# A change to a kernel

A Trainium2 kernel in Tile. Each change is traced through the code before it is run; then its result is given, and at the end why.

## The inputs

From the reference program:

~~~python
kernel_name = 'mk_macaron_d1_jaxref_r4_37a46c'
_drawn_inputs = setup_inputs
def setup_inputs(seed: int=0):
    np.random.seed(seed)
    _w = jnp.asarray
    def _L0_attn_setup():
        import jax, jax.numpy as jnp
        import numpy as np
        H = 16
        def _split_heads(t):
            B, N, D = t.shape
            return t.reshape(B, N, H, D // H).transpose(0, 2, 1, 3)
        key = jax.random.key(seed)
        ks = jax.random.split(key, 9)
        B, N, D = (4, 1024, 256)
        mk = lambda k, shape: jax.random.normal(k, shape, dtype=jnp.float32) * 0.02
        return {'x': jax.random.normal(ks[0], (B, N, D), dtype=jnp.float32), 'Wq': mk(ks[1], (D, D)), 'bq': mk(ks[2], (D,)), 'Wk': mk(ks[3], (D, D)), 'bk': mk(ks[4], (D,)), 'Wv': mk(ks[5], (D, D)), 'bv': mk(ks[6], (D,)), 'Wo': mk(ks[7], (D, D)), 'bo': mk(ks[8], (D,))}
    _L0_attn_in = _L0_attn_setup()
    def _L0_ffn_setup():
        import jax, jax.numpy as jnp
        import numpy as np
        E = 8
        K = 2
        CF = 1.25
        key = jax.random.key(seed)
        kx, kr, kg, ku, kd = jax.random.split(key, 5)
        D, F = (256, 1024)
        x = jax.random.normal(kx, (4, 512, D), dtype=jnp.float32)
        router_w = 0.02 * jax.random.normal(kr, (E, D), dtype=jnp.float32)
        wg = jax.random.normal(kg, (E, D, F), dtype=jnp.float32) / np.sqrt(D)
        wu = jax.random.normal(ku, (E, D, F), dtype=jnp.float32) / np.sqrt(D)
        wd = jax.random.normal(kd, (E, F, D), dtype=jnp.float32) / np.sqrt(F)
        return {'x': x, 'router_w': router_w, 'wg': wg, 'wu': wu, 'wd': wd}
    _L0_ffn_in = _L0_ffn_setup()
    _d = {'L0_attn_x': _L0_attn_in['x'], 'L0_attn_Wq': _L0_attn_in['Wq'], 'L0_attn_bq': _L0_attn_in['bq'], 'L0_attn_Wk': _L0_attn_in['Wk'], 'L0_attn_bk': _L0_attn_in['bk'], 'L0_attn_Wv': _L0_attn_in['Wv'], 'L0_attn_bv': _L0_attn_in['bv'], 'L0_attn_Wo': _L0_attn_in['Wo'], 'L0_attn_bo': _L0_attn_in['bo'], 'L0_ffn_router_w': _L0_ffn_in['router_w'], 'L0_ffn_wg': _L0_ffn_in['wg'], 'L0_ffn_wu': _L0_ffn_in['wu'], 'L0_ffn_wd': _L0_ffn_in['wd']}
    _x0 = _d['L0_attn_x']
    _d['L0_attn_x'] = jax.random.normal(jax.random.fold_in(jax.random.key(seed), 1), (4, 2048, 256), dtype=_x0.dtype)
    del _x0
    return _d
def setup_inputs(seed=0):
    import zlib
    import numpy as np
    out = dict(_drawn_inputs(seed))
    spreads = {}
    factors = {'L0_attn_Wq': 26.057,
     'L0_attn_bq': 200.0,
     'L0_attn_Wv': 8.0,
     'L0_attn_bv': 5.917,
     'L0_attn_Wo': 6.276}
    for name, (base, spread) in spreads.items():
        noise = np.random.default_rng([zlib.crc32(name.encode()), seed]).standard_normal(out[name].shape)
        drawn = base * np.exp(spread * noise) if base else spread * noise
        out[name] = jnp.asarray(drawn.astype(out[name].dtype))
    for name, factor in factors.items():
        out[name] = (out[name] * factor).astype(out[name].dtype)
    return out
~~~

## The kernel

This version passes the check below. Parts that the changes do not touch are left out, as marked.

~~~python
from contextlib import ExitStack
from itertools import chain
import concourse.bass as bass
import concourse.tile as tile
from concourse import mybir
from concourse.masks import make_identity
from concourse._compat import with_exitstack
F32 = mybir.dt.float32
F16 = mybir.dt.float16
I16 = mybir.dt.int16
I32 = mybir.dt.int32
AF = mybir.ActivationFunctionType
ALU = mybir.AluOpType
AX = mybir.AxisListType
PSUM = bass.MemoryType.PSUM
DRAM = bass.MemoryType.DRAM
P = 128
# ... lines 18 to 37 left out
):
    nc = tc.nc
    B, N, D = x_in.shape
    E, _, F = wg.shape
    NJ = N // P
    T = B * NJ
    DC = D // P
    FC = F // P
    CAP = max(1, int(1.25 * B * N / E))
    ST = CAP // P
# ... lines 48 to 50 left out
    const = ctx.enter_context(tc.tile_pool(name="const", bufs=1))
# ... lines 52 to 62 left out
    GT = T // (P // E)
    ident = const.tile([P, P], F32, name="ident")
    make_identity(nc, ident)
    ones = const.tile([P, P], F32, name="ones")
    nc.gpsimd.memset(ones, 1.0)
    row_of_ones = ones[:, :1].to_broadcast([P, GT * P])
    before = const.tile([P, P], F32, name="before")
    nc.gpsimd.affine_select(
        out=before, in_=ones, compare_op=ALU.is_gt, fill=0.0, base=0, pattern=[[1, P]], channel_multiplier=-1
    )
    heads = const.tile([P, P], F32, name="heads")
    nc.gpsimd.affine_select(
        out=heads, in_=ones, compare_op=ALU.is_ge, fill=0.0, base=0,
        pattern=[[-16, P // 16], [0, 16]], channel_multiplier=1,
    )
    nc.gpsimd.affine_select(
        out=heads, in_=heads, compare_op=ALU.is_ge, fill=0.0, base=15,
        pattern=[[16, P // 16], [0, 16]], channel_multiplier=-1,
    )
    rev = const.tile([P, E], F32, name="rev")
    nc.gpsimd.iota(rev, pattern=[[-1, E]], base=E, channel_multiplier=0, allow_small_or_imprecise_dtypes=True)
    count = const.tile([P, P], I16, name="count")
    nc.gpsimd.iota(count, pattern=[[1, P]], base=0, channel_multiplier=0)
    counts = const.tile([P, P, TG], I16, name="counts")
    nc.gpsimd.iota(counts, pattern=[[1, P], [0, TG]], base=0, channel_multiplier=0)
    from_below = const.tile([P, P + 1], F32, name="from_below")
    nc.gpsimd.iota(
        from_below, pattern=[[1, P + 1]], base=-1, channel_multiplier=0, allow_small_or_imprecise_dtypes=True
    )
    row_in = const.tile([P, 1], F32, name="row_in")
    nc.gpsimd.iota(row_in, pattern=[[0, 1]], base=0, channel_multiplier=1, allow_small_or_imprecise_dtypes=True)
    row_of = const.tile([P, T], F16, name="row_of")
    nc.gpsimd.iota(row_of, pattern=[[P, T]], base=0, channel_multiplier=0, allow_small_or_imprecise_dtypes=True)
    group = const.tile([P, P], F16, name="group")
    nc.gpsimd.tensor_copy(group, heads)
    ahead = const.tile([P, P], F16, name="ahead")
    nc.gpsimd.tensor_tensor(ahead, heads, before, ALU.mult)
    PAIR = 2
    SEG = P // PAIR
    half_of = const.tile([P, P], F16, name="half_of")
    nc.gpsimd.memset(half_of, 1.0)
    nc.gpsimd.affine_select(
        out=half_of, in_=half_of, compare_op=ALU.is_ge, fill=0.0, base=0,
        pattern=[[-SEG, PAIR], [0, SEG]], channel_multiplier=1,
    )
    nc.gpsimd.affine_select(
# ... lines 109 to 124 stand in the diff
    nc.gpsimd.memset(half_nowhere, (-1.0 - NOWHERE) / SEG)
    signs_short = const.tile([P, 1], F32, name="signs_short")
    nc.gpsimd.memset(signs_short, B * N - 2.0 * CAP + 1.0)
    minus_half = const.tile([P, 1], F32, name="minus_half")
    nc.gpsimd.memset(minus_half, -0.5)
    a_half = const.tile([P, 1], F32, name="a_half")
    nc.gpsimd.memset(a_half, 0.5)
    cap_part = const.tile([P, 1], F16, name="cap_part")
    nc.gpsimd.memset(cap_part, CAP * E / float(P))
    nowhere_part = const.tile([P, 1], F16, name="nowhere_part")
    nc.gpsimd.memset(nowhere_part, (-1.0 - NOWHERE) * E / P)
    minus_group = const.tile([P, P], F16, name="minus_group")
# ... lines 137 to 142 stand in the diff
    shift = const.tile([P, T], F32, name="shift")
    slot_lo = const.tile([P, E, T], I16, name="slot_lo")
    slot_hi = const.tile([P, E, T], I16, name="slot_hi")
    behind_lo = const.tile([P, E, T], F32, name="behind_lo")
    key2 = const.tile([P, GT * P], F32, name="key2")
    thr = const.tile([P, 1], F32, name="thr")
    found = const.tile([P, 1], F32, name="found")
    verdict = const.tile([P, 1], F32, name="verdict")
    scratch = const.tile([P, 2, GT * P], F16, name="scratch")
    signs = const.tile([P, 1], F16, name="signs")
    def after(ins, others, why):
# ... lines 154 to 160 left out
    def stay_busy(ps, n, cols=BANK):
        for _ in range(n):
            nc.tensor.matmul(ps[:, :cols], ident, row_of_ones[:, :cols], start=True, stop=True)
    def spread(ap, shape):
        return ap.to_broadcast(shape)
    def deviation(var, n, pool, dst, scale=1.0):
        ve = pool.tile([P, NJ], F32, tag="ve", name="ve", bufs=4)
        nc.gpsimd.tensor_scalar(ve[:, :n], var, scale, EPS, ALU.mult, ALU.add)
        nc.gpsimd.tensor_tensor(dst, ve[:, :n], spread(minus_half, [P, n]), ALU.pow)
    def norm_of(st, ts, pool):
        n = ts.stop - ts.start
        me, mo, ve, vo = (st[:, ts, k] for k in (1, 4, 2, 5))
# ... lines 173 to 175 left out
        nc.vector.tensor_tensor(d, me, mo, ALU.subtract)
# ... lines 177 to 179 left out
        deviation(v, n, pool, rstd[:, ts], 1.0 / D)
        nc.gpsimd.tensor_tensor(s, me, mo, ALU.add)
        nc.gpsimd.tensor_scalar(s, s, -0.5, None, ALU.mult)
        nc.gpsimd.tensor_tensor(shift[:, ts], s, rstd[:, ts], ALU.mult)
    def choose(xw, w, w0, ts, pool):
        n = ts.stop - ts.start
        full = [P, n, E]
        def new(name):
            return pool.tile([P, max(n, NJ), E], F32, tag=name, name=name, bufs=2 if n < T else 1)[:, :n, :]
        def small(name):
            return pool.tile([P, max(n, NJ)], F32, tag=name, name=name, bufs=2 if n < T else 1)[:, :n]
        def tt(o, a, b, op):
            nc.vector.tensor_tensor(o, a, b, op)
        def stt(o, a, c, b, op0, op1):
            nc.vector.scalar_tensor_tensor(o, a, c, b, op0, op1)
        def tok(a):
            return spread(a.unsqueeze(2), full)
        revs = spread(rev.unsqueeze(1), full)
        ex, tmp, p0, p1 = new("ex"), new("tmp"), new("p0"), new("p1")
        mx, rs, b1, sm = small("mx"), small("rs"), small("b1"), small("sm")
        tt(ex, xw[:, ts, D : D + E], tok(rstd[:, ts]), ALU.mult)
        yield
        nc.vector.tensor_reduce(mx, ex, AX.X, ALU.max)
        tt(ex, ex, tok(mx), ALU.subtract)
        nc.scalar.activation(ex, ex, AF.Exp)
        yield
        stt(tmp, ex, 1.0, revs, ALU.is_equal, ALU.mult)
        nc.vector.tensor_reduce(mx, tmp, AX.X, ALU.max)
        yield
        tt(p0, tmp, tok(mx), ALU.is_equal)
        nc.vector.tensor_reduce(sm, ex, AX.X, ALU.add)
        yield
        stt(ex, p0, -2.0, ex, ALU.mult, ALU.add)
        nc.vector.reciprocal(rs, sm)
        yield
        nc.vector.tensor_reduce(b1, ex, AX.X, ALU.max)
        tt(tmp, ex, tok(b1), ALU.is_equal)
        yield
        tt(tmp, tmp, revs, ALU.mult)
        tt(b1, b1, rs, ALU.mult)
        yield
        nc.vector.tensor_reduce(mx, tmp, AX.X, ALU.max)
        stt(sm, rs, 1e-6, b1, ALU.add, ALU.add)
        yield
        tt(p1, tmp, tok(mx), ALU.is_equal)
        nc.vector.reciprocal(sm, sm)
        yield
        tt(p1, p1, ex, ALU.mult)
        tt(rs, rs, sm, ALU.mult)
        yield
# ... lines 230 to 236 stand in the diff
            nc.scalar.activation(factor, by_token, AF.Sign)
            nc.scalar.mul(halves, by_token, 0.5)
        else:
            nc.gpsimd.tensor_scalar(halves, by_token, 0.5, None, ALU.mult)
            nc.gpsimd.tensor_scalar(factor, by_token, 0.0, None, ALU.is_gt)
        nc.gpsimd.tensor_tensor(by, factor, tok(shift[:, ts]), ALU.mult)
        nc.gpsimd.tensor_tensor(factor, factor, tok(rstd[:, ts]), ALU.mult)
    def write_rows(xw, to, ts):
        nc.sync.dma_start(out=tiles_of(to)[:, ts, :], in_=xw[:, ts, :])
    class Rest:
        def __init__(self, w, pool, ppool, tag):
            self.w, self.left = w, self.steps()
# ... lines 249 to 251 left out
        def step(self):
            next(self.left, None)
        def bank(self, name):
            return self.ppool.tile([P, BANK], F32, tag=self.tag, name=name, bufs=1)
        def search(self, key, unit, bits=15):
            nc.vector.memset(thr, unit * (0.5 - (1 << (bits - 1))))
            for n in range(bits):
                with nc.allow_low_precision(reason="sums of at most 512 signs are exact in half floats"):
                    nc.scalar.activation(
                        scratch[:, 0, :], key, AF.Sign, bias=thr, scale=1.0, accum_out=signs
                    )
                yield
                ps = self.bank("many")
                nc.tensor.matmul(ps[:, :1], group, signs, start=True, stop=True)
                nc.scalar.activation(verdict, ps[:, :1], AF.Sign, bias=signs_short, scale=1.0)
                last = n == bits - 1
                nc.scalar.activation(
                    thr, verdict, AF.Identity, bias=thr, scale=-unit * (0.5 if last else float(1 << (bits - 2 - n)))
                )
            nc.scalar.mul(found, thr, -1.0)
        def steps(self):
            ps = self.ppool.tile([P, GT, P], F32, tag="turn", name="turn", bufs=1)
            by_group = self.w.rearrange("p e (g r) -> p r (e g)", r=GT)
            for r in range(GT):
# ... lines 276 to 285 stand in the diff
            yield
# ... lines 287 to 294 stand in the diff
            for k, sums in enumerate((
                ((group, cap_part), (minus_ahead, parts[:, 1:2]), (minus_group, parts[:, 0:1])),
                ((group, nowhere_part), (ahead, parts[:, 1:2]), (ahead, parts[:, 0:1])),
# ... lines 298 to 314 stand in the diff
            for r in range(GT):
                nc.tensor.transpose(ps[:, r, :], St[:, r * P : (r + 1) * P], ident)
            slot = tie.bitcast(I16)
            nc.vector.tensor_scalar(
# ... lines 319 to 324 stand in the diff
            )
            nc.vector.tensor_scalar(
                slot_lo.rearrange("p e t -> p (e t)")[:, rest], slot[:, rest], P - 1, None, ALU.bitwise_and
            )
            nc.scalar.activation(behind_lo[:, PAIR:, :], slot_lo[:, PAIR:, :], AF.Identity, bias=a_half, scale=-1.0)
            yield
    def route(w0, rest, pool, ppool, beside=iter(())):
        def new(name, dtype=F16):
# ... lines 333 to 361 stand in the diff
        cnt = ppool.tile([P, 2], F32, tag="cnt", name="all", bufs=2)
        for k, sums in enumerate((
            ((half_of, half_cap), (minus_half_ahead, parts[:, 1:2]), (minus_half_of, parts[:, 0:1])),
            ((half_of, half_nowhere), (half_ahead, parts[:, 1:2]), (half_ahead, parts[:, 0:1])),
        )):
            for n, (a, b) in enumerate(sums):
                nc.tensor.matmul(cnt[:, k : k + 1], a, b, start=(n == 0), stop=(n == 2))
        place, nums = new("place", F32), one("nums", n=2)
        need_t, off = (nums[:, k : k + 1] for k in range(2))
        nc.vector.tensor_tensor_scan(place, row_of_ones[:, :P], tie, 0.0, ALU.mult, ALU.add)
        rest.step()
        nc.vector.tensor_copy(nums, cnt)
        nc.vector.scalar_tensor_tensor(tie, place, need_t, tie, ALU.is_le, ALU.mult)
        nc.vector.tensor_tensor(above, above, tie, ALU.add)
        nc.vector.scalar_tensor_tensor(off, need_t, 0.0, off, ALU.min, ALU.add)
        nc.vector.tensor_tensor_scan(place, row_of_ones[:, :P], above, 0.0, ALU.mult, ALU.add)
        nc.vector.scalar_tensor_tensor(place, place, off, above, ALU.add, ALU.mult)
        ps = ppool.tile([P, P], F32, tag="cnt", name="back", bufs=2)
        nc.tensor.transpose(ps, place, ident)
        slot = new("slot", I16)
        nc.vector.tensor_scalar(slot, ps, float(NOWHERE), None, ALU.add)
        first = slice(0, PAIR)
        nc.vector.tensor_scalar(
            slot_hi[:, first, :].rearrange("p e t -> p (e t)"), slot, 7, None, ALU.logical_shift_right
        )
        nc.vector.tensor_scalar(slot_lo[:, first, :].rearrange("p e t -> p (e t)"), slot, P - 1, None, ALU.bitwise_and)
        rest.step()
        nc.scalar.activation(behind_lo[:, first, :], slot_lo[:, first, :], AF.Identity, bias=a_half, scale=-1.0)
    class RowList:
        def __init__(self, e, pool, ppool, waited_for=False):
# ... lines 392 to 394 left out
        def high(self):
            hi = self.pool.tile([P, T * HI], F16, tag="hi", name="hi", bufs=1)
            hv = self.pool.tile([P, 2 * T * HI], F16, tag="hv", name="hv", bufs=1)
            at = slot_hi[:, self.e, :]
            if self.waited_for:
                shape = [P, HI, T // TG, TG]
                nc.vector.tensor_tensor(
                    hi.rearrange("p (i g t) -> p i g t", g=T // TG, t=TG),
                    spread(counts[:, :HI, :].unsqueeze(2), shape),
                    spread(at.rearrange("p (g t) -> p g t", t=TG).unsqueeze(1), shape), ALU.is_equal,
                )
                hv = hv.rearrange("p (k i t) -> p k i t", k=2, t=T)
                shape, hi = [P, HI, T], hi.rearrange("p (i t) -> p i t", t=T)
                nc.scalar.mul(hv[:, 0, :, :], hi, row_in)
                nc.vector.tensor_tensor(hv[:, 1, :, :], hi, spread(row_of.unsqueeze(1), shape), ALU.mult)
                self.hv = hv.rearrange("p k i t -> p t k i")
            else:
                shape, hi = [P, T, HI], hi.rearrange("p (t i) -> p t i", i=HI)
                nc.vector.tensor_tensor(
                    hi, spread(count[:, :HI].unsqueeze(1), shape), spread(at.unsqueeze(2), shape), ALU.is_equal
# ... lines 415 to 417 left out
                nc.vector.tensor_tensor(self.hv[:, :, 1, :], hi, spread(row_of.unsqueeze(2), shape), ALU.mult)
        def begin(self):
            self.ps = self.ppool.tile([P, BANK], F32, tag="one", name="ix", bufs=1)[:, : self.cols]
        def low(self, g):
            lo = self.pool.tile([P, TG * (P + 1)], F16, tag="lo", name="lo", bufs=8)
            if self.waited_for:
                at = slot_lo[:, self.e, g * TG : (g + 1) * TG]
                lo = lo[:, : TG * P].rearrange("p (s t) -> p s t", t=TG)
                nc.vector.tensor_tensor(lo, counts, spread(at.unsqueeze(1), [P, P, TG]), ALU.is_equal)
# ... lines 427 to 432 left out
        def products(self, g):
            lo = self.lo.pop(g)
            for t in range(g * TG, (g + 1) * TG):
                q = slice(t % Q * 32, t % Q * 32 + 32)
                nc.tensor.matmul(
                    self.ps[q, :], self.hv[:, t, :, :], lo[:, t % TG, :],
                    start=(t < Q), stop=(t >= T - Q),
                )
        def sum(self):
            self.sums = self.pool.tile([P, P], F32, tag="sums", name="sums", bufs=1)
            if self.waited_for:
                nc.scalar.copy(self.sums, self.ps)
            else:
                to = self.pool.tile([P, P + 1], F32, tag="to", name="to", bufs=1)
                nc.scalar.mul(to, self.ps, 0.5)
                nc.vector.tensor_tensor(self.sums, to[:, 1:], to[:, :P], ALU.subtract)
        def end(self):
            self.ps = self.ppool.tile([P, BANK], F32, tag="one", name="ixT", bufs=1)[:, :P]
            nc.tensor.transpose(self.ps, self.sums, ident)
            ixf = self.pool.tile([P, HI], F32, tag="ixf", name="ixf", bufs=2)
            nc.vector.tensor_reduce(ixf, self.ps.rearrange("p (g i) -> p i g", i=HI), AX.X, ALU.add)
            ix = self.pool.tile([P, HI], I32, tag="ixs", name="ixs", bufs=3)
# ... lines 455 to 471 left out
    def weight_sums(engine, e, wpool, weights, ws, *which):
        if e >= E:
            return
        for m in which:
# ... lines 476 to 479 left out
            for to, a, b, op in (
                (0, a21, a22, ALU.add), (1, o[:, m, 0, :], a11, ALU.subtract),
                (2, a11, a21, ALU.subtract), (3, a12, o[:, m, 1, :], ALU.subtract),
            ):
                engine.tensor_tensor(o[:, m, to, :], a, b, op)
                yield
    def experts(name, src, dst, wait_for, rest, weights, ws, wpool, lpool, pool, ppool):
        PER = ST // CH
        NL = T // TG
# ... lines 489 to 504 left out
        def norm(k, *tiles):
            for i in tiles:
                if k < len(chunks):
                    e, r = chunks[k][0], got[k][i]
                    row = r[:, 0:D]
                    by, of = (r[:, D + j * E + e : D + j * E + e + 1] for j in (1, 2))
                    if k == 0 and i % 2:
                        nc.vector.tensor_scalar(row, row, by, of, ALU.mult, ALU.add)
                    else:
                        nc.scalar.activation(row, row, AF.Identity, bias=of, scale=by)
        def turn(k, q):
# ... lines 516 to 520 left out
            ps = ppool.tile([P, BANK], F32, tag="tr", name="tr", bufs=1)
            for i in range(i0, i1):
                nc.tensor.transpose(
                    ps[:, (i - i0) * P : (i - i0 + 1) * P], got[k][i][:, c * P : (c + 1) * P], ident
                )
            nc.scalar.copy(turned[k][:, c, i0 * P : i1 * P], ps[:, : (i1 - i0) * P])
        def tt(o, a, b, op):
            nc.vector.tensor_tensor(o, a, b, op)
# ... lines 529 to 533 left out
        def sum_of_wd(k, j):
# ... lines 535 to 542 left out
            of = ((a21, a22, ALU.add), (o[:, 0], a11, ALU.subtract), (a11, a21, ALU.subtract),
                  (a12, o[:, 1], ALU.subtract))
            tt(o[:, j], *of[j])
        def sums_of_h(k, op, hq, hT):
            if k == len(chunks) - 1:
                return
            op(hT[:, 0, :], hq[:, 3, :], hq[:, 1, :], ALU.subtract)
            op(hq[:, 1, :], hq[:, 1, :], hq[:, 0, :], ALU.subtract)
            op(hT[:, 1, :], hq[:, 3, :], hq[:, 1, :], ALU.subtract)
            op(hT[:, 2, :], hq[:, 2, :], hT[:, 1, :], ALU.subtract)
        def sums_of_x(k):
# ... lines 554 to 558 left out
            tt(o[:, 0, :], b12, b11, ALU.subtract)
            tt(o[:, 1, :], b22, o[:, 0, :], ALU.subtract)
            tt(o[:, 2, :], b22, b12, ALU.subtract)
            tt(o[:, 3, :], b21, o[:, 1, :], ALU.subtract)
        def banks():
            return ppool.tile([P, 2, BANK], F32, tag="mm", name="mm", bufs=3)
        def units(k):
# ... lines 566 to 591 left out
            def finish(engine, p, qs=slice(0, 4)):
                engine.tensor_tensor(h(p)[:, qs, :], h(p)[:, qs, :], hT(p)[:, qs, :], ALU.mult)
            def first_product(p):
                ps = both(p, 0, 0, xT[:, 0, :BH])
                p1 = pool.tile([P, 2, BH], F32, tag="p1", name="p1", bufs=1)
                nc.scalar.copy(p1, ps)
                firsts[p] = ps, p1
            def sixth_product(p):
# ... lines 600 to 603 left out
                tt(u2s[p], firsts[p][1], ps, ALU.add)
            def second_product(p):
# ... lines 606 to 608 left out
                nc.scalar.copy(hT(p)[:, 0, :], c11[:, 1, :])
            first_product(0)
            if k == 0:
# ... lines 612 to 618 left out
                tt(block(0, 0), firsts[0][1], ps[:, :, :BH], ALU.add)
# ... lines 620 to 629 left out
            for p in range(NF):
                last = p == NF - 1
                u2, ps = u2s.pop(p), sixths.pop(p)
                for m in range(2):
                    product(p, m, ps[:, m, :], 2, None, x4[:, 2, :])
                tt(block(p, 3), u2, ps, ALU.add)
                early(k, p)
                tt(block(p, 2), block(p, 3), both(p, 1, 1, x4[:, 3, :]), ALU.add)
                if last:
                    silu(p, slice(2, 3))
                late(k, p)
                if k > 0:
# ... lines 642 to 647 stand in the diff
                        sums_of_h(k, gt, h(p - 1), hT(p - 1))
                    else:
                        sum_of_wd(k, 2)
                    first_product(p + 1)
                    sixth_product(p + 1)
                    aside(k)
# ... lines 654 to 659 stand in the diff
                        finish(nc.gpsimd, p)
                        sums_of_h(k, gt, h(p), hT(p))
                else:
# ... lines 663 to 668 stand in the diff
                    finish(nc.vector, p, slice(1, 4, 2))
                    sums_of_h(k, tt, h(p), hT(p))
                hs.append((h(p), hT(p)))
            return hs
        following = [RowList(0, lpool, ppool, waited_for=True)]
        ys, more = {}, []
        def next_list(k, lows=(), products=()):
            e = chunks[k][0]
            if k % PER == 0 and e + 1 < E:
                if 0 in lows:
                    following[0] = RowList(e + 1, lpool, ppool)
# ... lines 680 to 683 left out
                for g in lows:
                    following[0].low(g)
                return following[0]
        def aside(k):
            if k < PER:
                rest.step()
# ... lines 690 to 702 left out
        def send(k, *tiles):
# ... lines 704 to 706 left out
            ps = ppool.tile([P, BANK], F32, tag="tr", name="back", bufs=1)
            for n, i in enumerate(tiles):
                for j in range(DC):
                    nc.tensor.transpose(
                        ps[:, n * D + j * P : n * D + (j + 1) * P], y[:, j, i * P : (i + 1) * P], ident
                    )
            for n, i in enumerate(tiles):
# ... lines 714 to 716 left out
        def early(k, p):
# ... lines 718 to 724 left out
            if p < 3:
                next_list(k, lows=(p,))
# ... lines 727 to 731 left out
        def down(k, hs):
# ... lines 733 to 755 left out
            aside(k)
            next_list(k, lows=(4,))
# ... lines 758 to 761 left out
            elif e + 1 < E:
                following[0].high()
            turn(k + 1, 1)
            product(c11, block(0, 0), h(0), final)
            nc.scalar.copy(p1, c11)
            next_list(k, lows=(5,))
            product(two[:, 1], summed(2), hT(0), final)
            product(two[:, 0], summed(1), hT(1), final)
            aside(k)
            tt(u2, p1, two[:, 0], ALU.add)
            tt(u3, u2, two[:, 1], ALU.add)
            turn(k + 1, 3)
            product(c11, block(0, 1), h(2), more=True)
            nc.scalar.copy(own[:, 0, :], c11)
            next_list(k, lows=(6, 7))
# ... lines 777 to 781 left out
            tt(own[:, 3, :], u3, p5, ALU.add)
            sums_of_x(k + 1)
            aside(k)
            p4 = banks()[:, 0, :BH]
            product(p4, block(1, 1), hT(2))
            tt(own[:, 2, :], u3, p4, ALU.add)
            product(p5, summed(3), h(3), more=True)
            send(k, 0, 1)
            tt(own[:, 1, :], u2, p5, ALU.add)
# ... lines 791 to 794 left out
        def down_at_once(k, hs):
            e = chunks[k][0]
            order = [(i, p, j) for i in range(CH) for p in range(NF) for j in range(2)]
            order = sorted(order[: 4 * NF], key=lambda o: (o[1] == NF - 1, o[0])) + order[4 * NF :]
# ... lines 799 to 810 left out
        with tc.manual_schedule(engines=ENGINES - {mybir.EngineType.Pool}):
            rest.use(pool, ppool, "tr")
            first.high()
            rest.step()
            first.begin()
            for g in range(NL):
                first.low(g)
                first.products(g)
                if g in (2, 5):
                    rest.step()
            first.sum()
            lists[0] = first.end()
            rest.use(pool, ppool, "one")
            rest.step()
# ... lines 825 to 828 left out
            rest.step()
# ... lines 830 to 833 left out
            for k, (e, i0) in enumerate(chunks):
# ... lines 835 to 839 left out
    def attention_weights(pool, ppool):
# ... lines 841 to 852 left out
        yield
        nc.gpsimd.tensor_copy(wqx[:, :, D : D + E], wrx[:, :, :E])
        nc.gpsimd.memset(wqx[:, :, D + E :], -1.0 / D)
        for w in (wqx[:, :, 0:D], wvx):
            ps = ppool.tile([P, 2 * D], F32, tag="turn", name="means", bufs=1)
            for c in range(DC):
                nc.tensor.matmul(ps[:, :D], ones, w[:, c, :], start=(c == 0), stop=(c == DC - 1))
                yield
            mean = pool.tile([P, D], F32, tag="mean", name="mean", bufs=2)
            nc.scalar.mul(mean, ps[:, :D], 1.0 / D)
            nc.gpsimd.tensor_tensor(w, w, spread(mean.unsqueeze(1), [P, DC, D]), ALU.subtract)
            yield
        ps = ppool.tile([P, 2 * D], F32, tag="turn", name="woT", bufs=1)
        for c in range(DC):
            for k in range(DC):
                nc.tensor.transpose(
                    ps[:, c * D + k * P : c * D + (k + 1) * P], wox[:, k, c * P : (c + 1) * P], ident
                )
            yield
        woT = pool.tile([P, DC, D], F32, name="woT")
        nc.scalar.copy(woT, ps.rearrange("p (c e) -> p c e", c=DC))
        yield
        ps = ppool.tile([P, 2 * D], F32, tag="turn", name="wor", bufs=1)
        for k in range(DC):
# ... lines 877 to 881 left out
            yield
        nc.scalar.copy(wox[:, :, D:], ps[:, : DC * (E + 1)].rearrange("p (k e) -> p k e", k=DC))
        yield
        ps = ppool.tile([P, 2 * D], F32, tag="turn", name="bor", bufs=1)
        for c in range(DC):
# ... lines 887 to 889 left out
            yield
# ... lines 891 to 893 left out
    def attention(xw, w, w0, to, weights, pool, ppool):
# ... lines 895 to 898 left out
        nc.gpsimd.tensor_scalar(mask, heads, QSCALE * QSCALE, None, ALU.mult)
        PB = NJ // 2
        NP = T // 2
        xT, qp, qs, zs, eks, qT, mo, pcs = {}, {}, {}, {}, {}, {}, {}, {}
        squares = pool.tile([P, T], F32, name="squares")
# ... lines 904 to 914 left out
        def turn_x(i):
            ps = ppool.tile([P, 2, DC, P], F32, tag="tr", name="trx", bufs=2)
            for k in range(2):
                for c in range(DC):
                    nc.tensor.transpose(ps[:, k, c, :], xw[:, 2 * i + k, c * P : (c + 1) * P], ident)
            xT[i] = pool.tile([P, 2, DC, P], F32, tag="xT", name="xT", bufs=3)
            nc.scalar.copy(xT[i], ps)
# ... lines 922 to 929 left out
        def largest(i):
# ... lines 931 to 939 left out
            nc.vector.tensor_reduce(m, qs[i], AX.X, ALU.max)
            if i >= 4:
                nc.vector.tensor_copy(xw[:, 2 * i : 2 * i + 2, D:W1], qp[i][:, :, D:W1])
            nc.gpsimd.tensor_tensor(qs[i], qs[i], spread(m.unsqueeze(2), [P, 2 * H, H]), ALU.subtract)
        def exp(i):
            nc.scalar.activation(qs[i], qs[i], AF.Exp)
        def share(i):
            z = pool.tile([P, 2 * H], F32, tag="z", name="z", bufs=3)
            nc.vector.tensor_reduce(z, qs[i], AX.X, ALU.add)
            rz = pool.tile([P, 2 * H], F32, tag="rz", name="rz", bufs=3)
            nc.vector.reciprocal(rz, z)
            nc.gpsimd.tensor_tensor(qs[i], qs[i], spread(rz.unsqueeze(2), [P, 2 * H, H]), ALU.mult)
# ... lines 952 to 959 left out
        def turn_q(i):
            ps = ppool.tile([P, DC, 2, P], F32, tag="tr", name="trq", bufs=2)
            q = qs[i].rearrange("p (k h) d -> p k (h d)", k=2)
            for k in range(2):
                for c in range(DC):
                    nc.tensor.transpose(ps[:, c, k, :], q[:, k, c * P : (c + 1) * P], ident)
            qT[i] = pool.tile([P, DC, 2, P], F32, tag="qT", name="qT", bufs=PB + 3)
            nc.scalar.copy(qT[i], ps)
# ... lines 968 to 987 left out
        def context_2(b):
            g = parts[b]
            ps = ppool.tile([P, DC, D], F32, tag="tr", name="trg", bufs=2)
            for c in range(DC):
                for k in range(DC):
                    nc.tensor.transpose(ps[:, c, k * P : (k + 1) * P], g[:, k, c * P : (c + 1) * P], ident)
            gT = pool.tile([P, DC, D], F32, tag="gT", name="gT", bufs=1)
            nc.scalar.copy(gT, ps)
            parts[b] = gT
        def context_3(b):
            gT = parts[b]
            ps = ppool.tile([P, DC, D], F32, tag="tr", name="ctx", bufs=2)
            cxT = pool.tile([P, DC, P], F32, tag="cxT", name="cxT", bufs=1)
            for k in range(DC):
                ks = slice(k * P, (k + 1) * P)
# ... lines 1003 to 1011 left out
        def context_4(b):
# ... lines 1013 to 1018 left out
            nc.vector.tensor_tensor(mo[b], ps[:, :, 0:W1], spread(box.unsqueeze(1), [P, DC, W1]), ALU.add)
        def add_y(i):
            tag = "qp" if i >= NP - PB and i % 2 else "py"
            ps = ppool.tile([P, 2, 2 * D], F32, tag=tag, name="py", bufs=1)
# ... lines 1023 to 1036 left out
        def square_y(i):
            for t in (2 * i, 2 * i + 1):
                square = pool.tile([P, D], F32, tag="square", name="square", bufs=2)
                x, less = xw[:, t, 0:D], xw[:, t, W1 - 1 : W1]
                if t < T - 1:
                    nc.scalar.activation(square, x, AF.Square, bias=less, accum_out=squares[:, t : t + 1])
                else:
                    nc.vector.scalar_tensor_tensor(
                        square, x, less, x, ALU.add, ALU.mult, accum_out=squares[:, t : t + 1]
                    )
            if i % 2:
                ts = slice(2 * i - 2, 2 * i + 2)
                deviation(squares[:, ts], 4, pool, rstd[:, ts], 1.0 / D)
                nc.gpsimd.tensor_tensor(shift[:, ts], xw[:, ts, W1 - 1], rstd[:, ts], ALU.mult)
            stop = 0
            for n in (NJ, NJ, NJ - 4, NJ - 4, 8):
                stop += n
                if 2 * i + 2 == stop:
                    ts = slice(stop - n, stop)
                    choosing.append((ts, choose(xw, w, w0, ts, pool)))
        def choose_on(n, which=0):
            while len(choosing) > which and n:
                ts, steps = choosing[which]
                n -= 1
                if next(steps, 0) == 0:
                    write_rows(xw, to, ts)
                    choosing.pop(which)
# ... lines 1064 to 1067 left out
            stay_busy(ppool.tile([P, 2, 2 * D], F32, tag="py", name="py", bufs=1)[:, 0, :], 7)
# ... lines 1069 to 1120 left out
    def first_router(xw, w, w0, pool, ppool, beside):
        NQ = T // 4
        st = pool.tile([P, T, 6], F32, name="st")
        xT, lT = {}, {}
        def turn(q):
            xT[q] = pool.tile([P, DC, 4 * P], F32, tag="xT", name="xT", bufs=3)
            for c in range(DC):
                ps = ppool.tile([P, 4 * P], F32, tag="tr", name="tr", bufs=3)
                for k in range(4):
                    nc.tensor.transpose(
                        ps[:, k * P : (k + 1) * P], xw[:, 4 * q + k, c * P : (c + 1) * P], ident
                    )
                nc.scalar.copy(xT[q][:, c, :], ps)
        def logits(q):
# ... lines 1135 to 1143 left out
            nc.scalar.copy(lT[q], ps)
        def back(q):
            ps = ppool.tile([P, P], F32, tag="lb", name="lb", bufs=1)
            nc.tensor.transpose(ps, lT.pop(q), ident)
            nc.scalar.copy(
# ... lines 1149 to 1152 left out
        for q in range(NQ + 2):
            if q < NQ:
# ... lines 1155 to 1157 left out
                if q + 1 in norms:
                    norm_of(st, slice(4 * norms[q + 1], 4 * q + 4), pool)
# ... lines 1160 to 1163 left out
        for _ in choose(xw, w, w0, slice(0, T), pool):
            next(beside, None)
        for _ in beside:
            pass
    ENGINES = {mybir.EngineType.PE, mybir.EngineType.DVE, mybir.EngineType.Activation, mybir.EngineType.Pool}
    with tc.tile_pool(name="w1", bufs=2) as wpool:
        weights, ws = {}, {}
        read = tc.alloc_tile_pool(name="read", bufs=1, side="right")
        with tc.tile_pool(name="r1", bufs=1) as pool, tc.tile_pool(name="r1p", bufs=2, space=PSUM) as ppool:
            xw = read.tile([P, T, W], F32, name="xw")
            w = read.tile([P, E, T], F32, name="w")
            for t in range(0, T, JL):
                nc.sync.dma_start(out=xw[:, t : t + JL, 0:D], in_=x_tiles[:, t : t + JL, :])
            wr = pool.tile([E, D], F32, name="wr")
            nc.scalar.dma_start(out=wr, in_=router_w)
# ... lines 1179 to 1185 stand in the diff
                ps = ppool.tile([P, DC, P], F32, tag="turn", name="wrT", bufs=1)
                for c in range(DC):
                    nc.tensor.transpose(ps[:, c, :E], wr[:, c * P : (c + 1) * P], ident[:E, :E])
                wrT = pool.tile([P, DC, E], F32, name="wrT")
                nc.vector.tensor_copy(wrT, ps[:, :, :E])
                ps = ppool.tile([P, DC, P], F32, tag="turn", name="means", bufs=1)
                for c in range(DC):
                    nc.tensor.matmul(ps[:, 0, :E], ones, wrT[:, c, :], start=(c == 0), stop=(c == DC - 1))
                mean = pool.tile([P, E], F32, name="wr_mean")
                nc.vector.tensor_scalar(mean, ps[:, 0, :E], 1.0 / D, None, ALU.mult)
                nc.vector.tensor_tensor(
                    wrx[:, :, :E], wrT, spread(mean.unsqueeze(1), [P, DC, E]), ALU.subtract
                )
                first_router(xw, w, w0, pool, ppool, steps)
                batches = [slice(b * NJ, (b + 1) * NJ) for b in range(B)]
                for n, b in enumerate(batches[:2] + batches + batches[2:]):
                    if 2 <= n < B + 2:
                        write_rows(xw, rows[0], b)
                    else:
                        nc.sync.dma_start(out=acc_tiles[:, b, :], in_=xw[:, b, 0:D])
                route(w0, rest, pool, ppool, weight_sums(nc.gpsimd, 0, wpool, weights, ws, 0, 1))
        with tc.tile_pool(name="l1", bufs=1) as lpool:
            read.release()
            with tc.tile_pool(name="f1", bufs=1) as pool, tc.tile_pool(name="f1p", bufs=2, space=PSUM) as ppool:
                experts("first", rows[0], acc, [], rest, weights, ws, wpool, lpool, pool, ppool)
    stored = []
# ... lines 1212 to 1218 stand in the diff
        attention(xw, w, w0, rows[1], att_weights, pool, ppool)
    with tc.tile_pool(name="w2", bufs=2) as wpool:
        weights, ws = {}, {}
        for e in range(2):
            load_expert(e, wpool, weights)
        with tc.tile_pool(name="r2", bufs=1) as pool, tc.tile_pool(name="r2p", bufs=2, space=PSUM) as ppool:
            with tc.manual_schedule(engines=ENGINES):
                rest = Rest(w, pool, ppool, "lg")
                route(w0, rest, pool, ppool, weight_sums(nc.gpsimd, 0, wpool, weights, ws, 0, 1))
        with tc.tile_pool(name="l2", bufs=1) as lpool:
            kept.release()
            with tc.tile_pool(name="f2", bufs=1) as pool, tc.tile_pool(name="f2p", bufs=2, space=PSUM) as ppool:
                experts("second", rows[1], out_rows, stored, rest, weights, ws, wpool, lpool, pool, ppool)
# ... lines 1232 to 1236 left out
def kernel(**inputs):
# ... lines 1238 to 1248 left out
    for i, (shape, dtype) in enumerate(_OUTS):
# ... lines 1250 to 1256 left out
~~~

## The check

Each version is built for the chip and then run in the instruction-level simulator with its race detector on. The run must end, and the outputs must be finite and agree with the reference within bounds. A version can fail by a data race, a semaphore race, a deadlock, NaN or inf, wrong values, a read of memory that it has not written, or a refusal by the build. The simulator fills memory that was never written with NaN and refuses most reads of bytes that still belong to an earlier tile. Tile gives a tile its slot at its first write; tiles of one tag take their slots in the order in which the code first writes them, while other ready work may be reordered; a deadlock over slots is found when the kernel is built. The race detector takes semaphore waits and drains, with what follows from them, as order. Queue order serves between TensorE's matmuls and transposes, except in the row-tile case below; on another engine it does not order a compute instruction's write after an earlier compute instruction's read, whatever the distance. It also counts as data races, when nothing orders them, two engines on one PSUM bank and 32-partition quadrant, reads included; two matmuls from different row tiles of one tiling mode into one bank and quadrant; and two Pool instructions in which different Q7 cores both read or both write the same 16 partitions, the cores being counted from each operand's start partition. A wait on an engine's compute instruction covers its earlier compute instructions. Most reads of SBUF or PSUM bytes last written under another tensor's name are refused, padding included.

## Change 1, to the kernel above

~~~diff
--- before.py
+++ after.py
@@ -109,16 +109,12 @@
         out=half_of, in_=half_of, compare_op=ALU.is_ge, fill=0.0, base=SEG - 1,
         pattern=[[SEG, PAIR], [0, SEG]], channel_multiplier=-1,
     )
-    half4 = const.tile([P, P], F16, name="half4")
-    nc.gpsimd.tensor_scalar(half4, half_of, 4.0, None, ALU.mult)
     minus_half_of = const.tile([P, P], F16, name="minus_half_of")
     nc.gpsimd.tensor_scalar(minus_half_of, half_of, -1.0, None, ALU.mult)
     half_ahead = const.tile([P, P], F16, name="half_ahead")
     nc.gpsimd.tensor_tensor(half_ahead, half_of, before, ALU.mult)
     minus_half_ahead = const.tile([P, P], F16, name="minus_half_ahead")
     nc.gpsimd.tensor_scalar(minus_half_ahead, half_ahead, -1.0, None, ALU.mult)
-    short = const.tile([P, 1], F16, name="short")
-    nc.gpsimd.memset(short, -(CAP - 1.0) / SEG)
     half_cap = const.tile([P, 1], F16, name="half_cap")
     nc.gpsimd.memset(half_cap, CAP / float(SEG))
     half_nowhere = const.tile([P, 1], F16, name="half_nowhere")
@@ -137,6 +133,46 @@
     nc.gpsimd.tensor_scalar(minus_group, heads, -1.0, None, ALU.mult)
     minus_ahead = const.tile([P, P], F16, name="minus_ahead")
     nc.gpsimd.tensor_scalar(minus_ahead, ahead, -1.0, None, ALU.mult)
+    COPIES = 4
+    MARKS = PAIR * COPIES
+    QT = T * MARKS // P
+    PARTS = ((1 << 16, 2.0**-7), (1, 2.0**-23))
+    ROUNDS = 7
+    own_mark = const.tile([P, MARKS + 1], F16, name="own_mark")
+    nc.gpsimd.memset(own_mark, 0.0)
+    nc.gpsimd.tensor_scalar(own_mark[:, :MARKS], heads[:, :: P // MARKS], float(P), None, ALU.mult)
+    less_cap = const.tile([P, MARKS + 1], F16, name="less_cap")
+    nc.gpsimd.memset(less_cap, 60000.0)
+    lack = -(CAP - 1.0) * P / SEG
+    nc.gpsimd.tensor_scalar(
+        less_cap[:, :MARKS], half_of[:, :: P // MARKS], 60000.0 + lack, -60000.0, ALU.mult, ALU.add
+    )
+    ranks = const.tile([P, COPIES], F32, name="ranks")
+    nc.gpsimd.iota(ranks, pattern=[[1, COPIES]], base=1, channel_multiplier=0, allow_small_or_imprecise_dtypes=True)
+    which = const.tile([P, 1], F32, name="which")
+    inside = const.tile([P, MARKS], F32, name="inside")
+    nc.vector.tensor_tensor(
+        inside.rearrange("p (e g) -> p e g", e=PAIR),
+        heads[:, :: P // MARKS].rearrange("p (e g) -> p e g", e=PAIR),
+        ranks.unsqueeze(1).to_broadcast([P, PAIR, COPIES]), ALU.mult,
+    )
+    nc.vector.tensor_reduce(which, inside, AX.X, ALU.add)
+    steps_of = const.tile([P, len(PARTS), ROUNDS, MARKS + 1], F32, name="steps_of")
+    moves = const.tile([P, len(PARTS), ROUNDS + 1], F32, name="moves")
+    for part, (base, unit) in enumerate(PARTS):
+        strides = [unit * (COPIES + 1) ** (ROUNDS - 1 - n) for n in range(ROUNDS)] + [0.0]
+        for n in range(ROUNDS):
+            nc.gpsimd.memset(steps_of[:, part, n, :], strides[n])
+            nc.gpsimd.memset(moves[:, part, n : n + 1], strides[n + 1] - strides[n])
+        nc.gpsimd.memset(moves[:, part, ROUNDS:], strides[0])
+    nc.gpsimd.tensor_tensor(
+        moves.rearrange("p a n -> p (a n)"), moves.rearrange("p a n -> p (a n)"),
+        which.to_broadcast([P, len(PARTS) * (ROUNDS + 1)]), ALU.mult,
+    )
+    for part, (base, unit) in enumerate(PARTS):
+        nc.gpsimd.tensor_scalar(
+            moves[:, part, ROUNDS:], moves[:, part, ROUNDS:], float(base), None, ALU.add
+        )
     wrx = const.tile([P, DC, 32], F32, name="wrx")
     mv = const.tile([P, T, 2], F32, name="mv")
     rstd = const.tile([P, T], F32, name="rstd")
@@ -230,7 +266,13 @@
         tt(p0, p0, p1, ALU.add)
         yield
         by_token = w[:, :, ts].rearrange("p e t -> p t e")
-        tt(w0[:, :, ts].rearrange("p e t -> p t e"), p0[:, :, :PAIR], spread(rs.unsqueeze(2), [P, n, PAIR]), ALU.mult)
+        in_part = [P, PAIR, COPIES, n // QT]
+        for r in range(QT):
+            tt(
+                w0[:, r].rearrange("p (e g q) -> p e g q", e=PAIR, g=COPIES)[:, :, :, ts.start // QT : ts.stop // QT],
+                spread(p0[:, r::QT, :PAIR].rearrange("p q e -> p e q").unsqueeze(2), in_part),
+                spread(rs[:, r::QT].unsqueeze(1).unsqueeze(1), in_part), ALU.mult,
+            )
         nc.gpsimd.tensor_tensor(by_token, p0, tok(rs), ALU.mult)
         halves, factor, by = (xw[:, ts, D + k * E : D + (k + 1) * E] for k in range(3))
         if n == T:
@@ -276,10 +318,9 @@
                 nc.tensor.transpose(ps[:, r, :], by_group[:, r, :], ident)
             bits = ps.rearrange("p r q -> p (r q)").bitcast(I32)
             yield
-            high = self.pool.tile([P, GT * P], I32, name="high15")
+            high, low = key2.bitcast(I32), scratch[:, 1, :].bitcast(I16)
             nc.vector.tensor_scalar(high, bits, ((1 << 15) - 1) << 15, None, ALU.bitwise_and)
-            low = self.pool.tile([P, GT * P], I32, name="low15")
-            nc.vector.tensor_scalar(low, bits, (1 << 15) - 1, None, ALU.bitwise_and)
+            nc.vector.tensor_scalar(low, bits.bitcast(I16)[:, ::2], (1 << 15) - 1, None, ALU.bitwise_and)
             yield from self.search(high, float(1 << 15))
             yield
             nc.vector.scalar_tensor_tensor(key2, high, found, low, ALU.subtract, ALU.add)
@@ -287,8 +328,12 @@
             yield from self.search(key2, 1.0)
             yield
             tie, above = scratch[:, 0, :], scratch[:, 1, :]
+            left, right = slice(0, GT * P // 2), slice(GT * P // 2, GT * P)
+            nums = self.pool.tile([P, 2], F32, name="nums")
+            need_t, off = (nums[:, k : k + 1] for k in range(2))
             parts = self.pool.tile([P, 2], F16, name="parts")
             nc.vector.tensor_scalar(tie, key2, found, 0.0, ALU.is_equal, ALU.add, accum_out=parts[:, 1:2])
+            yield
             nc.vector.tensor_scalar(above, key2, found, 0.0, ALU.is_gt, ALU.add, accum_out=parts[:, 0:1])
             yield
             cnt = self.bank("all")
@@ -298,17 +343,26 @@
             )):
                 for n, (a, b) in enumerate(sums):
                     nc.tensor.matmul(cnt[:, k : k + 1], a, b, start=(n == 0), stop=(n == 2))
+            nc.vector.tensor_copy(nums, cnt[:, :2])
             St = key2
-            nc.vector.tensor_tensor_scan(St, row_of_ones, tie, 0.0, ALU.mult, ALU.add)
-            nums = self.pool.tile([P, 2], F32, name="nums")
-            need_t, off = (nums[:, k : k + 1] for k in range(2))
-            nc.vector.tensor_copy(nums, cnt[:, :2])
+            def scan(of, part):
+                initial = St[:, part.start - 1 : part.start] if part.start else 0.0
+                nc.vector.tensor_tensor_scan(
+                    St[:, part], row_of_ones[:, part], of[:, part], initial, ALU.mult, ALU.add
+                )
+            scan(tie, left)
+            yield
+            scan(tie, right)
             yield
             nc.vector.scalar_tensor_tensor(tie, St, need_t, tie, ALU.is_le, ALU.mult)
+            yield
             nc.vector.tensor_tensor(above, above, tie, ALU.add)
             nc.vector.scalar_tensor_tensor(off, need_t, 0.0, off, ALU.min, ALU.add)
             yield
-            nc.vector.tensor_tensor_scan(St, row_of_ones, above, 0.0, ALU.mult, ALU.add)
+            scan(above, left)
+            yield
+            scan(above, right)
+            yield
             nc.vector.scalar_tensor_tensor(St, St, off, above, ALU.add, ALU.mult)
             yield
             ps = self.bank("back").rearrange("p (r q) -> p r q", r=GT)
@@ -319,6 +373,7 @@
                 slot.rearrange("p (q r) -> p q r", r=GT), ps.rearrange("p r q -> p q r"),
                 float(NOWHERE), None, ALU.add,
             )
+            yield
             rest = slice(PAIR * T, E * T)
             nc.vector.tensor_scalar(
                 slot_hi.rearrange("p e t -> p (e t)")[:, rest], slot[:, rest], 7, None, ALU.logical_shift_right
@@ -333,29 +388,48 @@
             return pool.tile([P, P], dtype, name=name)
         def one(name, dtype=F32, n=1):
             return pool.tile([P, n], dtype, name=name)
+        ps = ppool.tile([P, QT, P], F32, tag="tr", name="copies", bufs=3)
+        for r in range(QT):
+            nc.tensor.transpose(ps[:, r, :], w0[:, r], ident)
+        bits = ps.rearrange("p r q -> p (r q)").bitcast(I32)
+        ups, lows, marks = (
+            pool.tile([P, QT * P], d, name=n) for n, d in (("ups", F32), ("lows", F32), ("marks", F16))
+        )
+        nc.vector.tensor_scalar(
+            ups.bitcast(I32), bits, 15, 143 << 23, ALU.logical_shift_right, ALU.bitwise_or
+        )
         ps = ppool.tile([P, P], F32, tag="cnt", name="pair", bufs=2)
-        nc.tensor.transpose(ps, w0.rearrange("p e t -> p (e t)"), ident)
+        nc.tensor.transpose(ps, rest.w.rearrange("p e t -> p (e t)")[:, : PAIR * T], ident)
         wt = new("wt", F32)
-        nc.vector.tensor_copy(wt, ps)
-        cand, low, high = one("cand", I32), one("low", I32), one("high", I32)
+        nc.scalar.copy(wt, ps)
+        cand, top = one("cand", I32), one("top", I32)
         cand_f = cand.bitcast(F32)
-        part = one("part", F16)
+        part, seen = one("part", F16), one("seen", n=MARKS + 1)
         above, tie = new("above"), new("tie")
-        nc.vector.memset(cand, 1 << 29)
-        for bit in range(29, -1, -1):
-            reach = ppool.tile([P, 4], F32, tag="cnt", name="reach", bufs=2)
-            nc.tensor.matmul(reach[:, :1], half4, short, start=True, stop=False)
-            nc.vector.tensor_scalar(above, wt, cand_f, 0.0, ALU.is_ge, ALU.add, accum_out=part)
-            nc.tensor.matmul(reach[:, :1], half4, part, start=False, stop=True)
-            next(beside, None)
-            half = 1 << (bit - 1) if bit else 0
-            nc.vector.tensor_scalar(low, cand, (1 << bit) | half, None, ALU.bitwise_xor)
-            nc.vector.tensor_scalar(high, cand, half, None, ALU.bitwise_xor)
-            nc.vector.tensor_scalar(
-                cand_f, reach[:, :1], low.bitcast(F32), high.bitcast(F32), ALU.max, ALU.min
-            )
-            if bit % 2 == 0 or bit == 27:
-                rest.step()
+        mark = one("mark")
+        for half, key in enumerate((ups, lows)):
+            nc.vector.tensor_copy(mark, moves[:, half, ROUNDS:])
+            for n in range(ROUNDS):
+                reach = ppool.tile([P, MARKS + 1], F32, tag="cnt", name="reach", bufs=2)
+                nc.tensor.matmul(reach, half_of, less_cap, start=True, stop=False)
+                nc.vector.tensor_scalar(marks, key, mark, 0.0, ALU.is_ge, ALU.add, accum_out=part)
+                nc.tensor.matmul(reach, part.to_broadcast([P, P]), own_mark, start=False, stop=True)
+                next(beside, None)
+                rungs = steps_of[:, half, n, :]
+                nc.vector.tensor_tensor(rungs[:, MARKS:], mark, moves[:, half, n : n + 1], ALU.add)
+                if half == n == 0:
+                    nc.vector.tensor_scalar(
+                        lows.bitcast(I32), bits, (1 << 15) - 1, 127 << 23, ALU.bitwise_and, ALU.bitwise_or
+                    )
+                nc.vector.scalar_tensor_tensor(seen, reach, 0.0, rungs, ALU.max, ALU.min, accum_out=mark)
+                if n % 5 != 4 or half:
+                    rest.step()
+            if half == 0:
+                nc.vector.tensor_scalar(top, mark.bitcast(I32), 15, None, ALU.logical_shift_left)
+                nc.vector.scalar_tensor_tensor(lows, ups, mark, lows, ALU.subtract, ALU.add)
+        nc.vector.scalar_tensor_tensor(
+            cand, mark.bitcast(I32), (1 << 15) - 1, top, ALU.bitwise_and, ALU.bitwise_or
+        )
         parts = one("parts", F16, 2)
         nc.vector.tensor_scalar(tie, wt, cand_f, 0.0, ALU.is_equal, ALU.add, accum_out=parts[:, 1:2])
         nc.vector.tensor_scalar(above, wt, cand_f, 0.0, ALU.is_gt, ALU.add, accum_out=parts[:, 0:1])
@@ -642,6 +716,8 @@
                     aside(k)
                 p5 = both(p, 0, None, x4[:, 0, :])
                 tt(block(p, 3), block(p, 3), p5, ALU.add)
+                if k == 0:
+                    aside(k)
                 if not last:
                     if p > 0:
                         finish(nc.vector, p - 1)
@@ -654,6 +730,8 @@
                     tt(block(p, 1), u2, onto(p, p5, 3, None, xT[:, 1, BH:]), ALU.add)
                     silu(p, slice(0 if k == p == 0 else 1, 4))
                     second_product(p + 1)
+                    if k > 0:
+                        aside(k)
                     if p == 0:
                         sum_of_wd(k, 3)
                     if p == NF - 2:
@@ -663,6 +741,7 @@
                     tt(block(p, 1), u2, p5, ALU.add)
                     silu(p, slice(3, 4))
                     finish(nc.vector, p, slice(0, 4, 2))
+                    aside(k)
                     next_list(k, lows=(3,))
                     tt(block(p, 1), block(p, 1), both(p, 3, None, xT[:, 1, BH:]), ALU.add)
                     silu(p, slice(1, 2))
@@ -1179,7 +1258,7 @@
             steps = attention_weights(pool, ppool)
             next(steps)
             load_expert(0, wpool, weights)
-            w0 = pool.tile([P, PAIR, T], F32, name="w0")
+            w0 = pool.tile([P, QT, P], F32, name="w0")
             rest = Rest(w, pool, ppool, "lg")
             with tc.manual_schedule(engines=ENGINES):
                 nc.gpsimd.memset(wrx, 0.0)
@@ -1212,7 +1291,7 @@
     kept = tc.alloc_tile_pool(name="kept", bufs=1, side="right")
     xw = kept.tile([P, T, W], F32, name="xw")
     w = kept.tile([P, E, T], F32, name="w")
-    w0 = kept.tile([P, PAIR, T], F32, name="w0")
+    w0 = kept.tile([P, QT, P], F32, name="w0")
     with tc.tile_pool(name="at", bufs=1) as pool, tc.tile_pool(name="atp", bufs=1, space=PSUM) as ppool:
         for t, n in [(0, 2), (2, 2)] + [(t, JL) for t in range(JL, T, JL)]:
             nc.sync.dma_start(out=xw[:, t : t + n, 0:D], in_=acc_tiles[:, t : t + n, :])
~~~

### Trace

1. Hunks in order.
   - Constants: `half4` and `short` go. `own_mark`, `less_cap`, `ranks`, `which`, `inside`, `steps_of` [128,2,7,9] and `moves` [128,2,8] arrive.
   - `choose`: `w0` becomes [P, QT, P], written by four DVE products per call.
   - `Rest.steps`: `high`/`low` move into `key2` and `scratch[:, 1, :]`; scans split in halves; more yields; `nums` copied earlier.
   - `route`: four transposes into tag `tr`, then a 5-way search in two parts of seven rounds replaces 30 bit rounds; fewer `rest.step()` and `next(beside)` calls.
   - `units`: three new `aside(k)` places.
   - `w0` allocations in `r1` and `kept` change shape.

2. Sizes: T = 64, E = 8, CAP = int(1.25·8192/8) = 1280, GT = 4, SEG = 64, MARKS = 8, QT = 64·8/128 = 4. `heads[k, ::16]` has column j set for k//16 == j. `inside` multiplies that by rank 1..4, so `which` = (p//16)%4 + 1. Each of these tiles is fully written before it is read: `own_mark` and `less_cap` by memset over all nine columns, `moves` in columns 0..6 and 7.

3. `w0` layout. `w0[:, r]` splits 128 columns as e=2, g=4, q=16. Token tile t = 4q + r takes `p0[:, r::QT]`. For `slice(0, 64)` q runs 0..15. The attention segments are 16, 16, 12, 12, 8, starting at 0, 16, 32, 44, 56; all divide by 4, giving q widths 4, 4, 3, 3, 2 that tile 0..15. So all 512 columns are written before the transposes. The operand has partitions plus three free dims, the rank `high()` uses in its `tensor_tensor`.

4. After the transpose, row e·64 + g·16 + q holds one tile per r: 16 rows × 512 columns is one whole copy of an expert's 8192 weights. The `copies` tile is 2 KiB, one bank. In `r1p` tag `tr` already has three slots; printed tags add up to tr 3, cnt 2, turn 1, lb 1, lg 1, that is 8. In `r2p`, `tr` adds three to cnt, turn and lg: 7. PSUM fits on the printed lines.

5. Are the keys legal floats? `ups` = (bits >> 15) | 143<<23 is 2^16 + k·2^-7, with k at most 0x7F00. Both immediates are below 2^31, and the Trainium skill on DVE scalar operands says raw-bit operations and shifts are exact on the 32-bit lane. `lows` is 1 + l·2^-23, first written in round 0 of the first part, long before it becomes `key`. Weights are nonnegative, so bit order is value order.

6. Round arithmetic. `lack` = -1279·128/64 = -2558, exact in half floats, as is 60000. The first matmul gives same-half columns 64·(-2558) = -163712, other-half columns -3,840,000 and column 8 +3,840,000. The second has stationary `part` broadcast, so every output row receives 128·count_j. Same half: 128·(count - 1279), at least 128 when the count reaches 1280, otherwise at most 0. Other half: at most -3,840,000 + 1,048,576, negative. All integers stay below 2^24.

7. `seen` clamps to [0, rungs]. The largest stride is 15625/128 = 122.07, below 128, so a passed mark adds exactly one stride. Column 8 gives mark + which·(s[n+1]-s[n]). Round 0: lo + passed·15625u + which·3125u. Round 3: the stride is 125u and the next 25u. Round 6: the next stride is 0, so every row of a half ends with the same mark. 5^7 = 78125 covers 32768. Values near 2^16 need steps of 2^-7, exactly fp32's spacing there. Does `accum_out` add although op1 is `min`? `square_y` accumulates a sum with op1 `mult`, so the passing code fixes it as an add.

8. Second part: `lows` = ups - mark + lows. A larger upper part gives at least 1 + 2^-7 (65536 units), a smaller one less than 1. Thresholds above 32767 could be tested, but only larger upper parts count there, fewer than CAP by the choice of the first mark. So none passes. With fewer than CAP nonzero weights both parts stay at their base and `cand` is 0, as a plain search would give.

9. Rebuild: mark bits 143<<23 | k shifted left 15 lose the exponent above bit 31, leaving k<<15; `& 0x7fff | top` adds l. `wt` now comes from `rest.w[:, :PAIR*T]`, in Pool's product p0·rs, while `cand` derives from DVE's. Same fp32 operands and a single multiply, so `is_equal` holds. Rows 0..63 are expert 0 in both layouts.

10. Hazards in a round: `reach` (tag `cnt`, two slots) is written by both matmuls, then read by DVE in that same round. `rest.step()` comes after and uses tag `lg` or `turn`, other banks. `mark` is read by `is_ge` and by the column-8 add before the accumulator rewrites it; Tile makes those waits. No slot is needed by a tile whose last reader comes later in code.

11. `Rest`: `low` is bits' low halfword & 0x7fff, a 2-byte PSUM read on 4-byte steps. The Trainium skill on PSUM allows reads of any dtype at element alignment; the narrow output is in SBUF. During the search ACT writes only `scratch[:, 0, :]`, so `low` survives; `above` takes that half only after `key2` is formed. `key2` is updated in place, element for element at 4 bytes. Since these are constants, leaving the `r1` pool midway is harmless. `scan(tie, right)` starts from column 255, written by `left`; `tie` and `above` have already read `key2`. An access-pattern `initial` is new; nothing printed settles its acceptance, though a per-partition scalar is an ordinary DVE operand.

12. Does the generator finish? New yields: 1, 15, 2, 15, 1, then 11 more: 45. Old: 40. `route` now calls 6 + 7 + 2 = 15 (old 18). `experts` prints 5 before the chunks. CH is left out; ten tiles in two chunks (PER = 2) and NF = 4 fit the printed list stages. Chunk 0: 4 + 3 + 1 + 3 = 11; chunk 1: 4 + 3 + 3 + 1 + 3 = 14. Total 45, against old 18 + 5 + 6 + 10 = 39 for 40. The old printed count was short by one and passed, so an omitted line supplies at least one; the new count suffices already. The list of expert 2 is first built in chunk 2, after all of them.

13. Do the new asides meet a live `one` bank? `begin` takes it for products that need `hv`, and `high()` is called in `down`, whereas the added places are in `units`. `cnt` and `back` are used up within one step each. The lines placing `begin` are left out, but nothing printed collides.

14. `beside` gets 14 calls; two matrices of four yields need 8. Space: constants grow about 0.5 KiB, `w0` 1.5 KiB; `r1`/`r2` gain about 5 KiB of keys and lose 4 KiB of `high15`/`low15`. The total cannot be formed.

15. No fault is found. The riskiest new access is the `mark` accumulation through `seen`; `rungs[:, MARKS:]` with strides below 128 closes it. What remains open is builder acceptance of the scan's `initial`, the broadcast stationary operand, and unseen space. The forecast is that the version passes.

Verdict before the run: it passes the check (chance of passing: 80 in 100).

### Result

The version passed the check.

## Why change 1 passed

A near version read memory that it had not written, or went out of bounds:

~~~text
RuntimeError: Attempt to read data for sbuf tensor behind_lo_172 (id: 44) accessed memory that's uninitialized
~~~

From that version to this one:

~~~diff
--- before.py
+++ after.py
@@ -742,4 +742,5 @@
                     silu(p, slice(3, 4))
                     finish(nc.vector, p, slice(0, 4, 2))
+                    aside(k)
                     next_list(k, lows=(3,))
                     tt(block(p, 1), block(p, 1), both(p, 3, None, xT[:, 1, BH:]), ALU.add)
~~~

The tightest point is the length of the `steps` generator, since experts 2 to 7 get `behind_lo[:, PAIR:, :]` only between its last two yields. The six new yields raise the printed count from 39 to 45, so call 45 makes that write. `route` now supplies 15 calls instead of 18, and `experts` prints 5 before its chunks.

The rest come from `aside`. With NF = 4 and PER = 2 (both inferred, resting on left-out lines), chunk 0 gives 4 + 3 + 1 + 3 = 11 and chunk 1 gives 4 + 3 + 3 + 1 + 3 = 14. The total is 45, with none to spare on the printed lines.

The near version lacks only the `aside(k)` after `finish(nc.vector, p, slice(0, 4, 2))`, which runs once per chunk. That leaves 43 calls, which stop before the call that fills `slot` and the one that writes `behind_lo`. The message names `behind_lo_172`. The likely reader is `low` for expert 2, called from `early` ahead of `following[0].high()`. The message does not name the reader.

The rule comes from the code and the message: a generator writes only as far as it is called, and the simulator refuses most reads of unwritten bytes, this one included.

On a chip. No chip run of this version is shown, and a pass in the simulator leaves that open.

The trace in hindsight. The forecast was right, and step 12 holds the deciding count: 45 yields, 45 calls. Two of its statements are false. "Old: 40" should be 39: 34 up to the end of the second search, then five. "The old printed count was short by one" is therefore also false, as it was 39 calls for 39 yields, and the omitted line inferred from it is unfounded. Step 15 names the `mark` accumulation as riskiest, while the near run shows the call count was the tight place.

PER = 2 and NF = 4 in step 12 rested on left-out lines; steps 13 and 14 also left the placing of `begin` and the space total open. The pass settles for the build and simulator the scan's `initial`, the broadcast stationary operand and the space.

To carry over. When yields are added to a generator advanced by scattered `step` calls, or such calls are removed, count the calls made before the first read of what its last stage writes, and compare them with the yields.
